# A change to a kernel

A Trainium2 kernel in raw Bass. Each change is traced through the code before it is run; then its result is given, and at the end why.

## The inputs

From the reference program:

~~~python
kernel_name = 'mk_adj_resnorm_d2_adj_r2_9b1f3f'
~~~

The reference program's inputs, by name, type and shape:

~~~text
x: float32 [8, 1024, 256]
adj: float32 [1024, 1024]
L0_gnn_W: float32 [256, 256]
L0_gnn_a: float32 [512, 1]
L0_gnn_beta: float32 [1]
L1_gnn_w3_w: float32 [256, 512]
L1_gnn_w3_b: float32 [256]
L1_gnn_u3_w: float32 [256, 256]
L1_gnn_u3_b: float32 [256]
L1_gnn_w4_w: float32 [256, 512]
L1_gnn_w4_b: float32 [256]
L1_gnn_w5_w: float32 [256, 512]
L1_gnn_w5_b: float32 [256]
L1_gnn_u5_w: float32 [256, 256]
L1_gnn_u5_b: float32 [256]
~~~

## The kernel

This version passes the check below. Parts that the changes do not touch are left out, as marked.

~~~python
from contextlib import ExitStack
import concourse.bass as bass
from concourse import mybir
F32 = mybir.dt.float32
F32R = mybir.dt.float32r
ALU = mybir.AluOpType
ACT = mybir.ActivationFunctionType
P = 128
BATCHES, NODES, FEAT = 8, 1024, 256
NT = NODES // P
KC = FEAT // P
HALF = 512
PER_BANK = HALF // P
HALVES = NODES // HALF
SLOPE, EPS = 0.2, 1e-5
LOWEST = -3.0e38
STEPS = 3
GROUP = NT // 2
EXT = FEAT + 2
def f32(ap):
    return ap.bitcast(F32)
def split_products(pairs):
    return [prod for w_hi, w_lo, m_hi, m_lo in pairs for prod in ((w_hi, m_hi), (w_hi, m_lo), (w_lo, m_hi))]
def attention_block(nc, x, adj, W, a, beta, x1_out, x1_hi_out, x1_lo_out):
    ctx = ExitStack()
    with ctx:
        def sb(name, shape, dt=F32):
            return ctx.enter_context(nc.sbuf_tensor(name, shape, dt))
        def sem(name):
            return ctx.enter_context(nc.semaphore(name))
# ... lines 31 to 40 left out
        beta_col = sb("beta_col", [P, 1])
        minus_half = sb("minus_half", [P, GROUP])
        x_in = sb("x_in", [P, NT, FEAT])
        x_res = sb("x_res", [P, NT, FEAT])
        xT_hi = sb("xT_hi", [P, KC, NODES], F32R)
        xT_lo = sb("xT_lo", [P, KC, NODES], F32R)
# ... lines 47 to 58 left out
        inv_sum = sb("inv_sum", [P, 2, NT])
        mixed = sb("mixed", [P, NT, FEAT])
        elu_neg = sb("elu_neg", [P, 2, GROUP * FEAT])
        stats = sb("stats", [P, 2, GROUP, 6])
        moments = sb("moments", [P, 2, GROUP, 2])
        var_eps = sb("var_eps", [P, 2, GROUP])
        rstd = sb("rstd", [P, 2, GROUP])
        x1 = sb("x1", [P, NT, FEAT])
        x1_hi = sb("x1_hi", [P, NT, FEAT], F32R)
        x1_lo = sb("x1_lo", [P, NT, FEAT], F32R)
        pT_bank = [[ctx.enter_context(nc.psum_tensor(f"pT_bank{k}{j}", [P, PER_BANK, P], F32))
                    for j in range(2)] for k in range(2)]
        mix_bank = [ctx.enter_context(nc.psum_tensor(f"mix_bank{k}", [P, HALF], F32)) for k in range(2)]
        prep_bank = [ctx.enter_context(nc.psum_tensor(f"prep_bank{k}", [P, HALF], F32)) for k in range(2)]
# ... lines 73 to 89 left out
        XT, ROW = 4, 2
        USES = XT + ROW + NT
        LOS = XT + NT
        def ahead(b, u, it, lead, following, stage):
            if it + lead < NT:
                stage(b, u, it + lead)
            elif following:
                stage(b + 1, 1 - u, it + lead - NT)
        def started(b, it):
            return it >= 2 or not (isinstance(b, int) and b == 0)
        def lo_count(r):
            return r + 1 if r < XT else XT if r < XT + ROW else r + 1 - ROW
        block = ctx.enter_context(nc.Block())
        @block.sync
        def _(sp):
            sp.dma_start(W_ext[:, :, 0:FEAT], W.rearrange("(k p) f -> p k f", p=P)).then_inc(weights_loaded, 16)
            sp.dma_start(a_row[:, :], a.rearrange("n o -> o n").to_broadcast([P, 2 * FEAT])).then_inc(weights_loaded, 16)
            sp.dma_start(beta_col[:, :], beta.rearrange("(o n) -> o n", o=1).to_broadcast([P, 1])).then_inc(weights_loaded, 16)
            def load_x(b, wait=True):
                if wait:
                    sp.wait_ge(prep_ready, USES * (b - 1) + XT)
                sp.dma_start(x_in[:, :, :], x_tiles[b]).then_inc(x_loaded, 16)
            def load_residual(b, wait=True):
                if wait:
                    sp.wait_ge(sum_ready, 2 * b)
                sp.dma_start(x_res[:, :, :], x_tiles[b]).then_inc(res_loaded, 16)
            def store(b, g):
                tiles = slice(g * GROUP, (g + 1) * GROUP)
                sp.wait_ge(x1_lo_ready, 2 * b + g + 1)
                for dst, src in ((x1_out, x1[:, tiles, :]), (x1_hi_out, f32(x1_hi[:, tiles, :])), (x1_lo_out, f32(x1_lo[:, tiles, :]))):
                    sp.dma_start(dst[b, :, tiles, :], src).then_inc(stored[g], 16)
            load_x(0, wait=False)
            sp.dma_start(adj_rows[:, :, :], adj.rearrange("(t p) m -> p t m", p=P)).then_inc(adj_loaded, 16)
            load_x(1)
            load_residual(0, wait=False)
            store(0, 0)
            with sp.Fori(1, BATCHES - 1) as b:
                load_x(b + 1)
                load_residual(b)
                store(b - 1, 1)
                store(b, 0)
            load_residual(BATCHES - 1)
            store(BATCHES - 2, 1)
            store(BATCHES - 1, 0)
            store(BATCHES - 1, 1)
            for g in range(2):
                sp.wait_ge(stored[g], 48 * BATCHES + 1)
        @block.tensor
        def _(pe):
            def prep(b, u, r):
                out = prep_bank[r % 2]
                if r >= 2 or not (isinstance(b, int) and b == 0):
                    pe.wait_ge(prep_hi, USES * b + r - 1)
                    lo = lo_count(r - 2) if r >= 2 else r - 1
                    pe.wait_ge(prep_lo, LOS * b + lo)
                    if r < 2:
                        pe.wait_ge(beta_h_ready, NT * b + r - 1)
                    elif r - 2 >= XT + ROW:
                        pe.wait_ge(beta_h_ready, NT * b + r - 2 - XT - ROW + 1)
                if r < XT:
                    if r == 0:
                        pe.wait_ge(x_loaded, 16 * b + 16)
                    k, half = divmod(r, HALVES)
                    for t in range(PER_BANK):
                        last = nc.tensor.transpose(out[:, t * P:(t + 1) * P],
                                                   x_in[:, half * PER_BANK + t, k * P:(k + 1) * P], ident[:, :])
                    last.then_inc(prep_ready, 1)
                    return
                if r == XT:
                    pe.wait_ge(prep_hi, USES * b + XT)
                    pe.wait_ge(prep_lo, LOS * b + XT)
                if r < XT + ROW:
                    cols = slice((r - XT) * HALF, (r - XT + 1) * HALF)
                    prods = split_products([(wa2_hi[:, k, :], wa2_lo[:, k, :], xT_hi[:, k, cols], xT_lo[:, k, cols])
                                            for k in range(KC)])
                    dst = out[:, :]
                else:
                    cols = slice((r - XT - ROW) * P, (r - XT - ROW + 1) * P)
                    prods = split_products([(xT_hi[:, k, cols], xT_lo[:, k, cols], W_hi[:, k, :], W_lo[:, k, :])
                                            for k in range(KC)])
                    dst = out[:, 0:EXT]
                for n, (w, m) in enumerate(prods):
                    last = nc.tensor.matmul(dst, w, m, start=(n == 0), stop=(n == len(prods) - 1))
                last.then_inc(prep_ready, 1)
            def turn_probs(b, u, it):
                pe.wait_ge(probs_ready, NT * b + it + 1)
                if started(b, it):
                    pe.wait_ge(pT_lo_ready, 2 * NT * b + 2 * it - 2)
                for j in range(2):
                    for t in range(PER_BANK):
                        cols = slice((j * PER_BANK + t) * P, (j * PER_BANK + t + 1) * P)
                        last = nc.tensor.matmul(pT_bank[it % 2][j][:, t, :], probs[it % 2][:, cols], ident[:, :],
                                                start=(t == 0), stop=False, is_transpose=True, skip_group_check=True)
                    last.then_inc(pT_ready, 1)
            def subtract_high(b, u, it):
                for j in range(2):
                    pe.wait_ge(pT_hi_ready, 2 * NT * b + 2 * it + j + 1)
                    nc.tensor.matmul(pT_bank[it % 2][j][:, :, :], minus_ident[:, :], pT_hi[it % 2][:, j * PER_BANK:(j + 1) * PER_BANK, :],
                                     start=False, stop=True, skip_group_check=True).then_inc(pT_rest, 1)
            def mix(b, u, it):
                if it == 0:
                    pe.wait_ge(prep_lo, LOS * b + LOS)
                pe.wait_ge(pT_lo_ready, 2 * NT * b + 2 * it + 2)
                if started(b, it):
                    pe.wait_ge(mixed_ready, NT * b + it - 1)
                prods = split_products([(pT_hi[it % 2][:, j, :], pT_lo[it % 2][:, j, :], h_hi[u][:, j, :], h_lo[u][:, j, :])
                                        for j in range(NT)])
                for n, (w, m) in enumerate(prods):
                    last = nc.tensor.matmul(mix_bank[it % 2][:, 0:FEAT], w, m, start=(n == 0), stop=(n == len(prods) - 1))
                last.then_inc(mix_ready, 1)
            def steps(b, u, its, following):
                for it in its:
                    ahead(b, u, it, 1, following, subtract_high)
                    mix(b, u, it)
                    ahead(b, u, it, 2, following, turn_probs)
                    if following and it >= 1:
                        prep(b + 1, 1 - u, 2 * it - 2)
                        prep(b + 1, 1 - u, 2 * it - 1)
            pe.wait_ge(ident_ready, 1)
            for r in range(USES):
                if r == XT:
                    pe.wait_ge(W_ready, 1)
                prep(0, 0, r)
            turn_probs(0, 0, 0)
            pe.wait_ge(minus_ready, 1)
            subtract_high(0, 0, 0)
            turn_probs(0, 0, 1)
            steps(0, 0, range(4), True)
            with pe.Fori(0, BATCHES // 2 - 1) as pair:
                for u in range(2):
                    steps(2 * pair + u, u, range(4, NT), True)
                    steps(2 * pair + u + 1, 1 - u, range(4), True)
            steps(BATCHES - 2, 0, range(4, NT), True)
            steps(BATCHES - 1, 1, range(NT), False)
        @block.scalar
        def _(act):
            def prep(b, u, r):
                act.wait_ge(prep_ready, USES * b + r + 1)
                src = prep_bank[r % 2]
                if r < XT:
                    k, half = divmod(r, HALVES)
                    nc.scalar.activation(xT_hi[:, k, half * HALF:(half + 1) * HALF], src[:, :], ACT.Copy).then_inc(prep_hi, 1)
                elif r < XT + ROW:
                    half = r - XT
                    nc.scalar.activation(s2_row[u][:, half * HALF:(half + 1) * HALF], src[:, :], ACT.Copy).then_inc(prep_hi, 1)
                else:
                    t = r - XT - ROW
                    nc.scalar.activation(h_hi[u][:, t, :], src[:, 0:FEAT], ACT.Copy).then_inc(prep_hi, 1)
                    nc.scalar.activation(beta_h[u][:, t, :], src[:, 0:FEAT], ACT.Copy, scale=beta_col[:, 0:1]).then_inc(beta_h_ready, 1)
            def score(b, u, it):
                act.wait_ge(prep_hi, USES * b + XT + ROW)
                act.wait_ge(prep_lo, LOS * b + XT + it + 1)
                if started(b, it):
                    act.wait_ge(probs_ready, NT * b + it - 1)
                nc.scalar.activation(logits[it % 2][:, :], s2_row[u][:, :], ACT.Identity,
                                     bias=s1[u][:, it:it + 1]).then_inc(logits_ready, 1)
            def exponentials(b, u, it):
                act.wait_ge(neg_max_ready, NT * b + it + 1)
                if started(b, it):
                    act.wait_ge(pT_ready, 2 * NT * b + 2 * it - 2)
                nc.scalar.activation(probs[it % 2][:, :], logits[it % 2][:, :], ACT.Exp, bias=neg_max[:, u, it:it + 1],
                                     accum_out=row_sum[:, u, it:it + 1]).then_inc(probs_ready, 1)
            def high_probs(b, u, it):
                if started(b, it):
                    act.wait_ge(mix_ready, NT * b + it - 1)
                for j in range(2):
                    act.wait_ge(pT_ready, 2 * NT * b + 2 * it + j + 1)
                    nc.scalar.activation(pT_hi[it % 2][:, j * PER_BANK:(j + 1) * PER_BANK, :], pT_bank[it % 2][j][:, :, :],
                                         ACT.Copy).then_inc(pT_hi_ready, 1)
            def low_probs(b, u, it):
                for j in range(2):
                    act.wait_ge(pT_rest, 2 * NT * b + 2 * it + j + 1)
                    nc.scalar.activation(pT_lo[it % 2][:, j * PER_BANK:(j + 1) * PER_BANK, :], pT_bank[it % 2][j][:, :, :],
                                         ACT.Copy).then_inc(pT_lo_ready, 1)
            def elu_exp(b, g):
                act.wait_ge(neg_ready, 2 * b + g + 1)
                nc.scalar.activation(elu_neg[:, g, :], elu_neg[:, g, :], ACT.Exp).then_inc(neg_exp_ready, 1)
            def steps(b, u, its, following, first=False):
                for it in its:
                    ahead(b, u, it, 1, following, low_probs)
                    ahead(b, u, it, 3, following, exponentials)
                    if it == 1 and not first:
                        elu_exp(b - 1, 1)
                    if it == 5:
                        elu_exp(b, 0)
                    ahead(b, u, it, 2, following, high_probs)
                    if following and it >= 1:
                        prep(b + 1, 1 - u, 2 * it - 2)
                        prep(b + 1, 1 - u, 2 * it - 1)
                    ahead(b, u, it, 4, following, score)
            act.wait_ge(weights_loaded, 48)
            for r in range(USES):
                prep(0, 0, r)
            score(0, 0, 0)
            score(0, 0, 1)
            exponentials(0, 0, 0)
            score(0, 0, 2)
            high_probs(0, 0, 0)
            exponentials(0, 0, 1)
            score(0, 0, 3)
            low_probs(0, 0, 0)
            exponentials(0, 0, 2)
            high_probs(0, 0, 1)
            steps(0, 0, range(4), True, first=True)
            with act.Fori(0, BATCHES // 2 - 1) as pair:
                for u in range(2):
                    steps(2 * pair + u, u, range(4, NT), True)
                    steps(2 * pair + u + 1, 1 - u, range(4), True)
            steps(BATCHES - 2, 0, range(4, NT), True)
            steps(BATCHES - 1, 1, range(NT), False)
            elu_exp(BATCHES - 1, 1)
        @block.vector
        def _(dve):
            def prep(b, u, r):
                if XT <= r < XT + ROW:
                    return
                src = prep_bank[r % 2]
                dve.wait_ge(prep_hi, USES * b + r + 1)
                if r < XT:
                    k, half = divmod(r, HALVES)
                    cols = slice(half * HALF, (half + 1) * HALF)
                    nc.vector.tensor_tensor(xT_lo[:, k, cols], src[:, :], f32(xT_hi[:, k, cols]), ALU.subtract).then_inc(prep_lo, 1)
                else:
                    t = r - XT - ROW
                    dve.wait_ge(beta_h_ready, NT * b + t + 1)
                    nc.vector.tensor_copy(s1[u][:, t:t + 1], src[:, FEAT:FEAT + 1])
                    nc.vector.tensor_tensor(h_lo[u][:, t, :], src[:, 0:FEAT], f32(h_hi[u][:, t, :]), ALU.subtract).then_inc(prep_lo, 1)
            def mask(b, u, it):
                dve.wait_ge(logits_ready, NT * b + it + 1)
                s = logits[it % 2][:, :]
                nc.vector.scalar_tensor_tensor(out=s, in0=s, scalar=SLOPE, in1=s, op0=ALU.mult, op1=ALU.max).then_inc(leaky, 1)
                dve.wait_ge(adj_loaded, 16)
                dve.wait_ge(leaky, NT * b + it + 1)
                nc.vector.tensor_tensor_reduce(logits[it % 2][:, :], logits[it % 2][:, :], adj_rows[:, it, :], 1.0, LOWEST,
                                               ALU.mult, ALU.max, row_max[:, u, it:it + 1]).then_inc(masked, 1)
                dve.wait_ge(masked, NT * b + it + 1)
                nc.vector.tensor_scalar(neg_max[:, u, it:it + 1], row_max[:, u, it:it + 1], -1.0, None,
                                        ALU.mult).then_inc(neg_max_ready, 1)
            def normalise_mix(b, u, it):
                dve.wait_ge(probs_ready, NT * b + it + 1)
                nc.vector.reciprocal(inv_sum[:, u, it:it + 1], row_sum[:, u, it:it + 1]).then_inc(inv_ready, 1)
                dve.wait_ge(inv_ready, NT * b + it + 1)
                dve.wait_ge(mix_ready, NT * b + it + 1)
                nc.vector.scalar_tensor_tensor(out=mixed[:, it, :], in0=mix_bank[it % 2][:, 0:FEAT],
                                               scalar=inv_sum[:, u, it:it + 1], in1=beta_h[u][:, it, :],
                                               op0=ALU.mult, op1=ALU.add).then_inc(mixed_ready, 1)
            def negative_part(b, g):
                dve.wait_ge(mixed_ready, NT * b + GROUP * (g + 1))
                nc.vector.tensor_scalar(elu_neg[:, g, :], mixed[:, g * GROUP:(g + 1) * GROUP, :].rearrange("p t f -> p (t f)"),
                                        0.0, None, ALU.min).then_inc(neg_ready, 1)
            def elu_and_moments(b, g):
                tiles = slice(g * GROUP, (g + 1) * GROUP)
                m = mixed[:, tiles, :].rearrange("p t f -> p (t f)")
                dve.wait_ge(neg_exp_ready, 2 * b + g + 1)
                nc.vector.scalar_tensor_tensor(out=m, in0=m, scalar=0.0, in1=elu_neg[:, g, :],
                                               op0=ALU.max, op1=ALU.add).then_inc(elu_ready, 1)
                dve.wait_ge(elu_ready, 2 * b + g + 1)
                dve.wait_ge(res_loaded, 16 * b + 16)
                nc.vector.scalar_tensor_tensor(out=m, in0=m, scalar=-1.0,
                                               in1=x_res[:, tiles, :].rearrange("p t f -> p (t f)"),
                                               op0=ALU.add, op1=ALU.add).then_inc(sum_ready, 1)
                dve.wait_ge(sum_ready, 2 * b + g + 1)
                for t in range(GROUP):
                    last = nc.vector.bn_stats(stats[:, g, t, :], mixed[:, g * GROUP + t, :])
                last.then_inc(stats_ready, 1)
                dve.wait_ge(adj_loaded, 16)
                dve.wait_ge(stats_ready, 2 * b + g + 1)
                for t in range(GROUP):
                    last = nc.vector.bn_aggr(moments[:, g, t, :], stats[:, g, t, :])
                last.then_inc(moments_ready, 1)
                dve.wait_ge(adj_loaded, 16)
                dve.wait_ge(moments_ready, 2 * b + g + 1)
                nc.vector.tensor_scalar(var_eps[:, g, :], moments[:, g, :, 1], EPS, None, ALU.add).then_inc(var_ready, 1)
            def normalise(b, g):
                tiles = slice(g * GROUP, (g + 1) * GROUP)
                dve.wait_ge(stored[g], 48 * b + 1)
                dve.wait_ge(rstd_ready, 2 * b + g + 1)
                for t in range(GROUP):
                    last = nc.vector.tensor_scalar(x1[:, g * GROUP + t, :], mixed[:, g * GROUP + t, :],
                                                   moments[:, g, t, 0:1], rstd[:, g, t:t + 1], ALU.subtract, ALU.mult)
                last.then_inc(x1_ready, 1)
                dve.wait_ge(x1_ready, 2 * b + g + 1)
                nc.vector.tensor_copy(x1_hi[:, tiles, :], x1[:, tiles, :]).then_inc(x1_hi_ready, 1)
            def steps(b, u, its, following, first=False):
                for it in its:
                    ahead(b, u, it, 3, following, mask)
                    if it >= 1:
                        normalise_mix(b, u, it - 1)
                    elif not first:
                        normalise_mix(b - 1, 1 - u, NT - 1)
                    if following and it >= 1:
                        prep(b + 1, 1 - u, 2 * it - 2)
                        prep(b + 1, 1 - u, 2 * it - 1)
                    if it == 4:
                        negative_part(b, 0)
                    if it == 0 and not first:
                        negative_part(b - 1, 1)
                    if it == 6:
                        elu_and_moments(b, 0)
                    if it == 7:
                        normalise(b, 0)
                    if it == 2 and not first:
                        elu_and_moments(b - 1, 1)
                    if it == 3 and not first:
                        normalise(b - 1, 1)
            for g in range(2):
                dve.sem_inc(stored[g], 1)
            dve.wait_ge(weights_loaded, 48)
            n = 0
            for k in range(KC):
                for c in range(2):
                    if n:
                        dve.wait_ge(wa_ready, n)
                    nc.vector.tensor_tensor_reduce(wa_scrap[:, :], W_ext[:, k, 0:FEAT], a_row[:, c * FEAT:(c + 1) * FEAT], 1.0, 0.0,
                                                   ALU.mult, ALU.add, W_ext[:, k, FEAT + c:FEAT + c + 1]).then_inc(wa_ready, 1)
                    n += 1
            dve.wait_ge(wa_ready, n)
            nc.vector.tensor_copy(W_hi[:, :, :], W_ext[:, :, :]).then_inc(W_hi_ready, 1)
            dve.wait_ge(W_hi_ready, 1)
            nc.vector.tensor_tensor(W_lo[:, :, :], W_ext[:, :, :], f32(W_hi[:, :, :]), ALU.subtract).then_inc(W_hi_ready, 1)
            dve.wait_ge(W_hi_ready, 2)
            for k in range(KC):
                nc.vector.tensor_copy(wa2_hi[:, k, :], f32(W_hi[:, k, FEAT + 1:EXT]).to_broadcast([P, P]))
                last = nc.vector.tensor_copy(wa2_lo[:, k, :], f32(W_lo[:, k, FEAT + 1:EXT]).to_broadcast([P, P]))
            last.then_inc(W_ready, 1)
            dve.wait_ge(ident_ready, 1)
            nc.vector.tensor_scalar(minus_ident[:, :], ident[:, :], -1.0, None, ALU.mult).then_inc(minus_ready, 1)
            for r in range(USES):
                prep(0, 0, r)
            for it in range(3):
                mask(0, 0, it)
            steps(0, 0, range(4), True, first=True)
            with dve.Fori(0, BATCHES // 2 - 1) as pair:
                for u in range(2):
                    steps(2 * pair + u, u, range(4, NT), True)
                    steps(2 * pair + u + 1, 1 - u, range(4), True)
            steps(BATCHES - 2, 0, range(4, NT), True)
            steps(BATCHES - 1, 1, range(NT), False)
            normalise_mix(BATCHES - 1, 1, NT - 1)
            negative_part(BATCHES - 1, 1)
            elu_and_moments(BATCHES - 1, 1)
            normalise(BATCHES - 1, 1)
        @block.gpsimd
        def _(pool):
            nc.gpsimd.memset(ident[:, :], 0.0).then_inc(ident_zero, 1)
            nc.gpsimd.memset(minus_half[:, :], -0.5).then_inc(ident_zero, 1)
            pool.wait_ge(ident_zero, 2)
            nc.gpsimd.affine_select(out=ident[:, :], in_=ident[:, :], compare_op=ALU.not_equal, fill=1.0, base=0,
                                    pattern=[[-1, P]], channel_multiplier=1).then_inc(ident_ready, 1)
            def group(b, g):
                tiles = slice(g * GROUP, (g + 1) * GROUP)
                pool.wait_ge(var_ready, 2 * b + g + 1)
                nc.gpsimd.tensor_tensor(rstd[:, g, :], var_eps[:, g, :], minus_half[:, :], ALU.pow).then_inc(rstd_ready, 1)
                pool.wait_ge(x1_hi_ready, 2 * b + g + 1)
                nc.gpsimd.tensor_tensor(x1_lo[:, tiles, :], x1[:, tiles, :], f32(x1_hi[:, tiles, :]),
                                        ALU.subtract).then_inc(x1_lo_ready, 1)
            with pool.Fori(0, BATCHES) as b:
                for g in range(2):
                    group(b, g)
def transposed_operands(nc, adj, w3_w, w4_w, w5_w, u3_w, u5_w, biases, ident, ident_r, adjT_hi, adjT_lo, gates_hi, gates_lo, bias):
    ctx = ExitStack()
    with ctx:
        def sb(name, shape, dt=F32):
            return ctx.enter_context(nc.sbuf_tensor(name, shape, dt))
        def sem(name):
            return ctx.enter_context(nc.semaphore(name))
# ... lines 456 to 459 left out
        bank = [ctx.enter_context(nc.psum_tensor(f"turn_bank{k}", [P, HALF], F32)) for k in range(4)]
# ... lines 461 to 464 left out
        MATS = len(square)
        block = ctx.enter_context(nc.Block())
        @block.sync
        def _(sp):
            for t in range(NT):
                sp.dma_start(adj_in[:, t, :], adj[t * P:(t + 1) * P, :]).then_inc(tile_loaded[t], 16)
        @block.gpsimd
        def _(pool):
            nc.gpsimd.memset(ident[:, :], 0.0).then_inc(zeroed, 1)
            pool.wait_ge(zeroed, 1)
            nc.gpsimd.affine_select(out=ident[:, :], in_=ident[:, :], compare_op=ALU.not_equal, fill=1.0, base=0,
                                    pattern=[[-1, P]], channel_multiplier=1).then_inc(ready_ident, 1)
        @block.tensor
        def _(pe):
            pe.wait_ge(ready_ident, 1)
            use = 0
            for m in range(MATS):
                pe.wait_ge(summed, m + 1)
                if use >= len(bank):
                    pe.wait_ge(turned_lo, use - len(bank) + 1)
                for k in range(KC):
                    for o in range(KC):
                        last = nc.tensor.transpose(bank[use % 4][:, k * FEAT + o * P:k * FEAT + (o + 1) * P],
                                                   square[m][:, o, k * P:(k + 1) * P], ident[:, :])
                last.then_inc(turned, 1)
                use += 1
            for t in range(NT):
                pe.wait_ge(tile_loaded[t], 16)
                for half in range(HALVES):
                    pe.wait_ge(turned_lo, use - len(bank) + 1)
                    for j in range(PER_BANK):
                        col = half * HALF + j * P
                        last = nc.tensor.transpose(bank[use % 4][:, j * P:(j + 1) * P], adj_in[:, t, col:col + P], ident[:, :])
                    last.then_inc(turned, 1)
                    use += 1
        def targets():
            for m in range(MATS):
                yield gates_hi[m][:, :, :], gates_lo[m][:, :, :], (0.5 if m == MATS - 1 else 1.0), "p (k n) -> p k n", KC
            for t in range(NT):
                for half in range(HALVES):
                    tiles = slice(half * PER_BANK, (half + 1) * PER_BANK)
                    yield adjT_hi[:, tiles, t * P:(t + 1) * P], adjT_lo[:, tiles, t * P:(t + 1) * P], 1.0, "p (k n) -> p k n", PER_BANK
        @block.scalar
        def _(act):
            for n, w in enumerate((w3_w, w4_w, w5_w)):
                act.dma_start(wide[n][:, :, :], w.rearrange("(k p) i -> p k i", p=P)).then_inc(loaded, 16)
            for dst, w in ((square[1], u3_w), (square[4], u5_w)):
                act.dma_start(dst[:, :, :], w.rearrange("(k p) i -> p k i", p=P)).then_inc(loaded, 16)
            for n, b in enumerate(biases):
                act.dma_start(bias_in[:, n, :], b.rearrange("(k p) -> p k", p=P), allow_slow_non_contiguous=True).then_inc(loaded, 16)
            for use, (hi, _lo, factor, pattern, k) in enumerate(targets()):
                act.wait_ge(turned, use + 1)
                nc.scalar.activation(hi, bank[use % 4][:, :].rearrange(pattern, k=k), ACT.Copy, scale=factor).then_inc(turned_hi, 1)
        @block.vector
        def _(dve):
            dve.wait_ge(loaded, 16 * 10)
            def halves(n):
                return wide[n][:, :, 0:FEAT], wide[n][:, :, FEAT:2 * FEAT]
            nc.vector.tensor_tensor(square[0][:, :, :], *halves(0), ALU.add).then_inc(summed, 1)
            nc.vector.tensor_tensor(square[2][:, :, :], *halves(1), ALU.add).then_inc(bias_sum, 1)
            dve.wait_ge(summed, 1)
            dve.wait_ge(bias_sum, 1)
            nc.vector.tensor_tensor(square[2][:, :, :], square[2][:, :, :], square[0][:, :, :], ALU.subtract).then_inc(summed, 2)
            nc.vector.tensor_tensor(square[3][:, :, :], *halves(2), ALU.add).then_inc(summed, 2)
            w3_b, u3_b, w4_b, w5_b, u5_b = (bias_in[:, n, :] for n in range(5))
            for n, (a, b) in enumerate(((w3_b, u3_b), (w4_b, u3_b), (w5_b, u5_b))):
                nc.vector.tensor_tensor(bias[:, n, :], a, b, ALU.add).then_inc(bias_sum, 1)
            dve.wait_ge(bias_sum, 4)
            nc.vector.tensor_scalar(bias[:, 0:2, :], bias[:, 0:2, :], 0.5, None, ALU.mult).then_inc(bias_ready, 1)
            dve.wait_ge(ready_ident, 1)
            nc.vector.tensor_copy(ident_r[:, :], ident[:, :]).then_inc(ident_r_ready, 1)
            for use, (hi, lo, factor, pattern, k) in enumerate(targets()):
                dve.wait_ge(turned_hi, use + 1)
                nc.vector.scalar_tensor_tensor(out=lo, in0=bank[use % 4][:, :].rearrange(pattern, k=k), scalar=factor,
                                               in1=f32(hi), op0=ALU.mult, op1=ALU.subtract).then_inc(turned_lo, 1)
def gated_block(nc, x1_in, x1_hi_in, x1_lo_in, out, ident, ident_r, adjT_hi, adjT_lo, gates_hi, gates_lo, bias):
    ctx = ExitStack()
    with ctx:
        def sb(name, shape, dt=F32):
            return ctx.enter_context(nc.sbuf_tensor(name, shape, dt))
        def sem(name):
            return ctx.enter_context(nc.semaphore(name))
# ... lines 547 to 564 left out
        lower = [ctx.enter_context(nc.psum_tensor(f"lower{k}", [P, HALF], F32)) for k in range(4)]
        upper = [ctx.enter_context(nc.psum_tensor(f"upper{k}", [P, HALF], F32)) for k in range(4)]
# ... lines 567 to 580 left out
        PAIRS, TURNS = BATCHES // 2, 2 * STEPS
        out_tiles = out.rearrange("b (t p) f -> b p t f", p=P)
        PIECES = [(c, o) for c in range(HALVES) for o in range(KC)]
        def half(c):
            return slice(c * HALF, (c + 1) * HALF)
        def chunk(k):
            return slice(k * P, (k + 1) * P)
        block = ctx.enter_context(nc.Block())
        @block.sync
        def _(sp):
            def load_state(pair, s, wait=True):
                if wait:
                    sp.wait_ge(adj_done, 4 * (TURNS * pair + s))
                b = 2 * pair + s
                sp.dma_start(f32(h_hi[:, :, :]), x1_hi_in[b]).then_inc(state_loaded, 16)
                sp.dma_start(f32(h_lo[:, :, :]), x1_lo_in[b]).then_inc(state_loaded, 16)
            def load_residual(b, wait=True):
                if wait:
                    sp.wait_ge(stored, 16 * b)
                sp.dma_start(result[:, :, :], x1_in[b]).then_inc(residual_loaded, 16)
            def store(b):
                sp.wait_ge(y_normal, b + 1)
                sp.dma_start(out_tiles[b], result[:, :, :]).then_inc(stored, 16)
            load_state(0, 0, wait=False)
            load_residual(0, wait=False)
            load_state(0, 1)
            with sp.Fori(0, PAIRS - 1) as pair:
                load_state(pair + 1, 0)
                store(2 * pair)
                load_residual(2 * pair + 1)
                load_state(pair + 1, 1)
                store(2 * pair + 1)
                load_residual(2 * pair + 2)
            store(BATCHES - 2)
            load_residual(BATCHES - 1)
            store(BATCHES - 1)
            sp.wait_ge(stored, 16 * BATCHES)
        @block.gpsimd
        def _(pool):
            nc.gpsimd.memset(minus_half[:, :], -0.5).then_inc(power_ready, 1)
            pool.wait_ge(power_ready, 1)
            with pool.Fori(0, BATCHES) as b:
                pool.wait_ge(y_var, b + 1)
                nc.gpsimd.tensor_tensor(rstd[:, :], var_eps[:, :], minus_half[:, :], ALU.pow).then_inc(y_rstd, 1)
        @block.tensor
        def _(pe):
            def neighbours(n, pair, step, c):
                for f in range(KC):
                    q = 2 * c + f
                    if not (isinstance(n, int) and n == 0):
                        pe.wait_ge(cand_ready, 4 * n - 4 + q + 1)
                    prods = [prod for m in range(NT) for prod in (
# ... lines 633 to 638 left out
            def turn_first(n, pair, s):
                for q, (c, k) in enumerate(PIECES):
                    if not (isinstance(n, int) and n == 0):
                        pe.wait_ge(r_ready, 4 * n - 4 + q + 1)
                    for t in range(PER_BANK):
                        dst = upper[q][:, t * P:(t + 1) * P]
                        nc.tensor.matmul(dst, h_hi[:, c * PER_BANK + t, chunk(k)], ident_r[:, :], start=(t == 0), stop=False,
                                         skip_group_check=True)
                        last = nc.tensor.matmul(dst, h_lo[:, c * PER_BANK + t, chunk(k)], ident_r[:, :], start=False, stop=True,
                                                skip_group_check=True)
                    last.then_inc(first_turned, 1)
            def turn_back(n, s, q):
# ... lines 651 to 656 left out
            def gate(bank_, prods, start, stop):
                for i, (w, m) in enumerate(prods):
                    last = nc.tensor.matmul(bank_, w, m, start=(start and i == 0), stop=(stop and i == len(prods) - 1),
                                            skip_group_check=True)
                return last
            def weights(g, o, hi, lo, cols):
                return split_products([(gates_hi[g][:, k, chunk(o)], gates_lo[g][:, k, chunk(o)], hi[:, k, cols], lo[:, k, cols])
                                       for k in range(KC)])
            def update(n, pair, step, s, c):
                for o in range(KC):
                    q = 2 * c + o
                    if not (isinstance(n, int) and n == 0) and step:
                        pe.wait_ge(r_ready, 4 * n - 4 + q + 1)
                    pe.wait_ge(hT_lo_ready[s], 4 * (STEPS * pair + step) + 4)
                    gate(upper[q][:, :], weights(U3, o, hT_hi[s], hT_lo[s], half(c)), True, False)
                    pe.wait_ge(aT_lo_ready, 4 * n + 2 * c + 2)
                    gate(upper[q][:, :], weights(W3, o, aT_hi, aT_lo, half(c)), False, True).then_inc(z_done, 1)
            def reset_gate(n, c):
                for o in range(KC):
                    q = 2 * c + o
                    pe.wait_ge(z_ready, 4 * n + q + 1)
                    gate(upper[q][:, :], weights(W43, o, aT_hi, aT_lo, half(c)), False, True).then_inc(r_done, 1)
            def candidate_neighbours(n, back, c):
                for o in range(KC):
                    q = 2 * c + o
                    if back is not None:
                        pe.wait_ge(back[0], back[1] + q + 1)
                    gate(lower[q][:, :], weights(W5, o, aT_hi, aT_lo, half(c)), True, False)
            def candidate_reset(n, c):
                pe.wait_ge(reset_lo_ready, 4 * n + 2 * c + 2)
                for o in range(KC):
                    gate(lower[2 * c + o][:, :], weights(U5, o, reset_hi, reset_lo, slice(0, HALF)), False, True).then_inc(cand_done, 1)
            def turn(pair, j, first=False):
                n = TURNS * pair + j
                step, s = divmod(j, 2)
# ... lines 692 to 699 left out
                back = None
                if not first:
                    pe.wait_ge(hT_ready, 4 * n)
                    back = (y_ready, 8 * pair - 4 if j == 0 else 8 * pair) if j in (0, TURNS - 1) else (h_lo_ready, 16 * pair + 4 * (j - 1))
                def back_half(c):
                    if not first:
                        pe.wait_ge(aT_lo_ready, 4 * n + 2 * c + 2)
                        for q in (2 * c, 2 * c + 1):
                            turn_back(n, 1 - s, q)
# ... lines 709 to 717 left out
                candidate_reset(n, 1)
            turn(0, 0, first=True)
            with pe.Fori(0, PAIRS - 1) as pair:
                for j in range(1, TURNS):
# ... lines 722 to 730 left out
        def _(act):
            def neighbours_hi(n, c):
                for f in range(KC):
                    q = 2 * c + f
                    act.wait_ge(adj_done, 4 * n + q + 1)
                    nc.scalar.activation(aT_hi[:, f, half(c)], lower[q][:, :], ACT.Copy).then_inc(aT_hi_ready, 1)
            def first_state(pair, s):
                for q, (c, k) in enumerate(PIECES):
                    act.wait_ge(first_turned, 8 * pair + 4 * s + q + 1)
                    nc.scalar.activation(hT[s][:, k, half(c)], upper[q][:, :], ACT.Copy).then_inc(hT_copied, 1)
                    nc.scalar.activation(hT_hi[s][:, k, half(c)], upper[q][:, :], ACT.Copy).then_inc(hT_hi_ready[s], 1)
            def state_hi(pair, j):
                n = TURNS * pair + j
                for q in range(4):
                    act.wait_ge(turned_back, 4 * n - 4 + q + 1)
                    nc.scalar.activation(h_hi[:, 2 * q:2 * q + 2, :], lower[q][:, :].rearrange("p (t f) -> p t f", t=2),
                                         ACT.Copy).then_inc(h_hi_ready, 1)
            def update(n, c):
                for o in range(KC):
                    q = 2 * c + o
                    act.wait_ge(z_done, 4 * n + q + 1)
                    nc.scalar.activation(z_tanh[:, o, half(c)], upper[q][:, :], ACT.Tanh, bias=bias[:, 0, o:o + 1],
                                         scale=0.5).then_inc(z_ready, 1)
# ... lines 754 to 775 left out
            def new_state_hi(n, s, c):
                for o in range(KC):
                    act.wait_ge(hT_ready, 4 * n + 2 * c + o + 1)
                    nc.scalar.activation(hT_hi[s][:, o, half(c)], hT[s][:, o, half(c)], ACT.Copy).then_inc(hT_hi_ready[s], 1)
            def turn(pair, j, first=False):
                n = TURNS * pair + j
                step, s = divmod(j, 2)
# ... lines 783 to 785 left out
                neighbours_hi(n, 1)
                if j not in (0, TURNS - 1):
                    state_hi(pair, j)
                update(n, 0)
# ... lines 790 to 808 left out
        def _(dve):
            def neighbours_lo(n, c):
                for f in range(KC):
                    q = 2 * c + f
                    dve.wait_ge(aT_hi_ready, 4 * n + q + 1)
                    nc.vector.tensor_tensor(aT_lo[:, f, half(c)], lower[q][:, :], f32(aT_hi[:, f, half(c)]),
                                            ALU.subtract).then_inc(aT_lo_ready, 1)
            def first_state_lo(pair, s):
                for q, (c, k) in enumerate(PIECES):
                    dve.wait_ge(hT_hi_ready[s], 4 * STEPS * pair + q + 1)
                    nc.vector.tensor_tensor(hT_lo[s][:, k, half(c)], upper[q][:, :], f32(hT_hi[s][:, k, half(c)]),
                                            ALU.subtract).then_inc(hT_lo_ready[s], 1)
            def state_lo(pair, j):
                for q in range(4):
                    dve.wait_ge(h_hi_ready, 16 * pair + 4 * (j - 1) + q + 1)
                    nc.vector.tensor_tensor(h_lo[:, 2 * q:2 * q + 2, :], lower[q][:, :].rearrange("p (t f) -> p t f", t=2),
                                            f32(h_hi[:, 2 * q:2 * q + 2, :]), ALU.subtract).then_inc(h_lo_ready, 1)
# ... lines 826 to 848 left out
            def new_state_lo(pair, step, s, c):
                for o in range(KC):
                    dve.wait_ge(hT_hi_ready[s], 4 * (STEPS * pair + step + 1) + 2 * c + o + 1)
                    nc.vector.tensor_tensor(hT_lo[s][:, o, half(c)], hT[s][:, o, half(c)], f32(hT_hi[s][:, o, half(c)]),
                                            ALU.subtract).then_inc(hT_lo_ready[s], 1)
            def add_residual(b, back):
                dve.wait_ge(residual_loaded, 16 * b + 16)
                for q in range(4):
                    tiles = slice(2 * q, 2 * q + 2)
                    dve.wait_ge(turned_back, back + q + 1)
                    nc.vector.tensor_tensor(result[:, tiles, :], lower[q][:, :].rearrange("p (t f) -> p t f", t=2),
                                            result[:, tiles, :], ALU.add).then_inc(y_ready, 1)
            def result_norm(b):
                for q in range(4):
# ... lines 863 to 873 left out
            def result_scale(b):
                dve.wait_ge(y_rstd, b + 1)
                for t in range(NT):
                    last = nc.vector.tensor_scalar(result[:, t, :], result[:, t, :], moments[:, t, 0:1], rstd[:, t:t + 1],
                                                   ALU.subtract, ALU.mult)
                last.then_inc(y_normal, 1)
            def turn(pair, j, first=False):
                n = TURNS * pair + j
                step, s = divmod(j, 2)
                b = None if first else 2 * pair - 1 if j == 0 else 2 * pair if j == TURNS - 1 else None
                neighbours_lo(n, 0)
                if step == 0:
                    first_state_lo(pair, s)
                neighbours_lo(n, 1)
                if b is not None:
                    add_residual(b, 4 * n - 4)
                elif not first:
                    state_lo(pair, j)
                reset_gate(n, s, 0)
                if b is not None:
                    result_norm(b)
                reset_gate(n, s, 1)
# ... lines 896 to 899 left out
                if step < STEPS - 1:
                    new_state_lo(pair, step, s, 1)
                if b is not None:
                    result_scale(b)
            turn(0, 0, first=True)
            with dve.Fori(0, PAIRS - 1) as pair:
                for j in range(1, TURNS):
                    turn(pair, j)
                turn(pair + 1, 0)
            for j in range(1, TURNS):
                turn(PAIRS - 1, j)
            add_residual(BATCHES - 1, 4 * (TURNS * PAIRS) - 4)
            result_norm(BATCHES - 1)
            result_scale(BATCHES - 1)
def graph_network(nc, x, adj, W, a, beta, w3_w, w3_b, u3_w, u3_b, w4_w, w4_b, w5_w, w5_b, u5_w, u5_b, out):
    shape = [BATCHES, P, NT, FEAT]
    x1, x1_hi, x1_lo = (nc.dram_tensor(name, shape, F32, kind="Internal").ap() for name in ("x1_rows", "x1_hi_rows", "x1_lo_rows"))
    attention_block(nc, x, adj, W, a, beta, x1, x1_hi, x1_lo)
    with ExitStack() as ctx:
        def sb(name, shape, dt=F32):
            return ctx.enter_context(nc.sbuf_tensor(name, shape, dt))
# ... lines 921 to 928 left out
_INS = ['x', 'adj', 'L0_gnn_W', 'L0_gnn_a', 'L0_gnn_beta', 'L1_gnn_w3_w', 'L1_gnn_w3_b', 'L1_gnn_u3_w', 'L1_gnn_u3_b',
        'L1_gnn_w4_w', 'L1_gnn_w4_b', 'L1_gnn_w5_w', 'L1_gnn_w5_b', 'L1_gnn_u5_w', 'L1_gnn_u5_b']
_OUTS = [((8, 1024, 256), 'float32')]
def kernel(**inputs):
# ... lines 933 to 938 left out
    for name in _INS:
        a = _np.ascontiguousarray(inputs[name])
        arrays[f"in_{name}_dram"] = a
        args.append(nc.dram_tensor(f"in_{name}_dram", a.shape, _mybir.dt.from_np(a.dtype), kind="ExternalInput").ap())
    for i, (shape, dtype) in enumerate(_OUTS):
        dt = _mybir.dt.from_np(_np.dtype(dtype))
        args.append(nc.dram_tensor(f"out_{i}_dram", shape, dt, kind="ExternalOutput").ap())
# ... lines 946 to 950 left out
~~~

## The check

Each version is built for the chip and then run in the instruction-level simulator with its race detector on. The run must end, and the outputs must be finite and agree with the reference within bounds. A version can fail by a data race, a semaphore race, a deadlock, NaN or inf, wrong values, a read of memory that it has not written, or a refusal by the build. The simulator fills memory that was never written with NaN and refuses most reads of bytes that still belong to an earlier tile. The race detector takes semaphore waits and drains, with what follows from them, as order. Queue order serves between TensorE's matmuls and transposes, except in the row-tile case below; on another engine it does not order a compute instruction's write after an earlier compute instruction's read, whatever the distance. It also counts as data races, when nothing orders them, two engines on one PSUM bank and 32-partition quadrant, reads included; two matmuls from different row tiles of one tiling mode into one bank and quadrant; and two Pool instructions in which different Q7 cores both read or both write the same 16 partitions, the cores being counted from each operand's start partition. A wait on an engine's compute instruction covers its earlier compute instructions. Most reads of SBUF or PSUM bytes last written under another tensor's name are refused, padding included.

## Change 1, to the kernel above

~~~diff
--- before.py
+++ after.py
@@ -122,12 +122,12 @@
             sp.dma_start(adj_rows[:, :, :], adj.rearrange("(t p) m -> p t m", p=P)).then_inc(adj_loaded, 16)
             load_x(1)
             load_residual(0, wait=False)
-            store(0, 0)
             with sp.Fori(1, BATCHES - 1) as b:
                 load_x(b + 1)
+                store(b - 1, 0)
                 load_residual(b)
                 store(b - 1, 1)
-                store(b, 0)
+            store(BATCHES - 2, 0)
             load_residual(BATCHES - 1)
             store(BATCHES - 2, 1)
             store(BATCHES - 1, 0)
@@ -202,9 +202,9 @@
                     ahead(b, u, it, 1, following, subtract_high)
                     mix(b, u, it)
                     ahead(b, u, it, 2, following, turn_probs)
-                    if following and it >= 1:
-                        prep(b + 1, 1 - u, 2 * it - 2)
-                        prep(b + 1, 1 - u, 2 * it - 1)
+                    if following and it < USES // 2:
+                        prep(b + 1, 1 - u, 2 * it)
+                        prep(b + 1, 1 - u, 2 * it + 1)
             pe.wait_ge(ident_ready, 1)
             for r in range(USES):
                 if r == XT:
@@ -214,12 +214,12 @@
             pe.wait_ge(minus_ready, 1)
             subtract_high(0, 0, 0)
             turn_probs(0, 0, 1)
-            steps(0, 0, range(4), True)
+            steps(0, 0, range(6), True)
             with pe.Fori(0, BATCHES // 2 - 1) as pair:
                 for u in range(2):
-                    steps(2 * pair + u, u, range(4, NT), True)
-                    steps(2 * pair + u + 1, 1 - u, range(4), True)
-            steps(BATCHES - 2, 0, range(4, NT), True)
+                    steps(2 * pair + u, u, range(6, NT), True)
+                    steps(2 * pair + u + 1, 1 - u, range(6), True)
+            steps(BATCHES - 2, 0, range(6, NT), True)
             steps(BATCHES - 1, 1, range(NT), False)
         @block.scalar
         def _(act):
@@ -267,16 +267,16 @@
             def steps(b, u, its, following, first=False):
                 for it in its:
                     ahead(b, u, it, 1, following, low_probs)
+                    ahead(b, u, it, 4, following, score)
                     ahead(b, u, it, 3, following, exponentials)
                     if it == 1 and not first:
                         elu_exp(b - 1, 1)
                     if it == 5:
                         elu_exp(b, 0)
                     ahead(b, u, it, 2, following, high_probs)
-                    if following and it >= 1:
-                        prep(b + 1, 1 - u, 2 * it - 2)
-                        prep(b + 1, 1 - u, 2 * it - 1)
-                    ahead(b, u, it, 4, following, score)
+                    if following and it < USES // 2:
+                        prep(b + 1, 1 - u, 2 * it)
+                        prep(b + 1, 1 - u, 2 * it + 1)
             act.wait_ge(weights_loaded, 48)
             for r in range(USES):
                 prep(0, 0, r)
@@ -290,12 +290,12 @@
             low_probs(0, 0, 0)
             exponentials(0, 0, 2)
             high_probs(0, 0, 1)
-            steps(0, 0, range(4), True, first=True)
+            steps(0, 0, range(6), True, first=True)
             with act.Fori(0, BATCHES // 2 - 1) as pair:
                 for u in range(2):
-                    steps(2 * pair + u, u, range(4, NT), True)
-                    steps(2 * pair + u + 1, 1 - u, range(4), True)
-            steps(BATCHES - 2, 0, range(4, NT), True)
+                    steps(2 * pair + u, u, range(6, NT), True)
+                    steps(2 * pair + u + 1, 1 - u, range(6), True)
+            steps(BATCHES - 2, 0, range(6, NT), True)
             steps(BATCHES - 1, 1, range(NT), False)
             elu_exp(BATCHES - 1, 1)
         @block.vector
@@ -337,17 +337,19 @@
                 dve.wait_ge(mixed_ready, NT * b + GROUP * (g + 1))
                 nc.vector.tensor_scalar(elu_neg[:, g, :], mixed[:, g * GROUP:(g + 1) * GROUP, :].rearrange("p t f -> p (t f)"),
                                         0.0, None, ALU.min).then_inc(neg_ready, 1)
-            def elu_and_moments(b, g):
-                tiles = slice(g * GROUP, (g + 1) * GROUP)
-                m = mixed[:, tiles, :].rearrange("p t f -> p (t f)")
+            def add_parts(b, g):
+                m = mixed[:, g * GROUP:(g + 1) * GROUP, :].rearrange("p t f -> p (t f)")
                 dve.wait_ge(neg_exp_ready, 2 * b + g + 1)
                 nc.vector.scalar_tensor_tensor(out=m, in0=m, scalar=0.0, in1=elu_neg[:, g, :],
                                                op0=ALU.max, op1=ALU.add).then_inc(elu_ready, 1)
+            def add_residual(b, g):
+                m = mixed[:, g * GROUP:(g + 1) * GROUP, :].rearrange("p t f -> p (t f)")
                 dve.wait_ge(elu_ready, 2 * b + g + 1)
                 dve.wait_ge(res_loaded, 16 * b + 16)
                 nc.vector.scalar_tensor_tensor(out=m, in0=m, scalar=-1.0,
-                                               in1=x_res[:, tiles, :].rearrange("p t f -> p (t f)"),
+                                               in1=x_res[:, g * GROUP:(g + 1) * GROUP, :].rearrange("p t f -> p (t f)"),
                                                op0=ALU.add, op1=ALU.add).then_inc(sum_ready, 1)
+            def take_moments(b, g):
                 dve.wait_ge(sum_ready, 2 * b + g + 1)
                 for t in range(GROUP):
                     last = nc.vector.bn_stats(stats[:, g, t, :], mixed[:, g * GROUP + t, :])
@@ -361,37 +363,48 @@
                 dve.wait_ge(moments_ready, 2 * b + g + 1)
                 nc.vector.tensor_scalar(var_eps[:, g, :], moments[:, g, :, 1], EPS, None, ALU.add).then_inc(var_ready, 1)
             def normalise(b, g):
-                tiles = slice(g * GROUP, (g + 1) * GROUP)
                 dve.wait_ge(stored[g], 48 * b + 1)
                 dve.wait_ge(rstd_ready, 2 * b + g + 1)
                 for t in range(GROUP):
                     last = nc.vector.tensor_scalar(x1[:, g * GROUP + t, :], mixed[:, g * GROUP + t, :],
                                                    moments[:, g, t, 0:1], rstd[:, g, t:t + 1], ALU.subtract, ALU.mult)
                 last.then_inc(x1_ready, 1)
+            def high_part(b, g):
+                tiles = slice(g * GROUP, (g + 1) * GROUP)
                 dve.wait_ge(x1_ready, 2 * b + g + 1)
                 nc.vector.tensor_copy(x1_hi[:, tiles, :], x1[:, tiles, :]).then_inc(x1_hi_ready, 1)
             def steps(b, u, its, following, first=False):
                 for it in its:
-                    ahead(b, u, it, 3, following, mask)
+                    if following and 1 <= it <= USES // 2:
+                        prep(b + 1, 1 - u, 2 * it - 2)
+                        prep(b + 1, 1 - u, 2 * it - 1)
+                    if not first:
+                        if it == 0:
+                            normalise(b - 1, 0)
+                            normalise_mix(b - 1, 1 - u, NT - 1)
+                            negative_part(b - 1, 1)
+                        if it == 1:
+                            high_part(b - 1, 0)
+                            add_parts(b - 1, 1)
+                        if it == 2:
+                            add_residual(b - 1, 1)
+                        if it == 3:
+                            take_moments(b - 1, 1)
+                        if it == 4:
+                            normalise(b - 1, 1)
+                        if it == 5:
+                            high_part(b - 1, 1)
                     if it >= 1:
                         normalise_mix(b, u, it - 1)
-                    elif not first:
-                        normalise_mix(b - 1, 1 - u, NT - 1)
-                    if following and it >= 1:
-                        prep(b + 1, 1 - u, 2 * it - 2)
-                        prep(b + 1, 1 - u, 2 * it - 1)
                     if it == 4:
                         negative_part(b, 0)
-                    if it == 0 and not first:
-                        negative_part(b - 1, 1)
+                    if it == 5:
+                        add_parts(b, 0)
                     if it == 6:
-                        elu_and_moments(b, 0)
+                        add_residual(b, 0)
                     if it == 7:
-                        normalise(b, 0)
-                    if it == 2 and not first:
-                        elu_and_moments(b - 1, 1)
-                    if it == 3 and not first:
-                        normalise(b - 1, 1)
+                        take_moments(b, 0)
+                    ahead(b, u, it, 4, following, mask)
             for g in range(2):
                 dve.sem_inc(stored[g], 1)
             dve.wait_ge(weights_loaded, 48)
@@ -416,19 +429,21 @@
             nc.vector.tensor_scalar(minus_ident[:, :], ident[:, :], -1.0, None, ALU.mult).then_inc(minus_ready, 1)
             for r in range(USES):
                 prep(0, 0, r)
-            for it in range(3):
+            for it in range(4):
                 mask(0, 0, it)
-            steps(0, 0, range(4), True, first=True)
+            steps(0, 0, range(6), True, first=True)
             with dve.Fori(0, BATCHES // 2 - 1) as pair:
                 for u in range(2):
-                    steps(2 * pair + u, u, range(4, NT), True)
-                    steps(2 * pair + u + 1, 1 - u, range(4), True)
-            steps(BATCHES - 2, 0, range(4, NT), True)
+                    steps(2 * pair + u, u, range(6, NT), True)
+                    steps(2 * pair + u + 1, 1 - u, range(6), True)
+            steps(BATCHES - 2, 0, range(6, NT), True)
             steps(BATCHES - 1, 1, range(NT), False)
+            normalise(BATCHES - 1, 0)
             normalise_mix(BATCHES - 1, 1, NT - 1)
             negative_part(BATCHES - 1, 1)
-            elu_and_moments(BATCHES - 1, 1)
-            normalise(BATCHES - 1, 1)
+            high_part(BATCHES - 1, 0)
+            for stage in (add_parts, add_residual, take_moments, normalise, high_part):
+                stage(BATCHES - 1, 1)
         @block.gpsimd
         def _(pool):
             nc.gpsimd.memset(ident[:, :], 0.0).then_inc(ident_zero, 1)
~~~

### Trace

1. Hunks in order.
   - sync: `store(b, 0)` moves from the end of trip b to after `load_x(b + 1)` of the next trip, as `store(b - 1, 0)`; `store(BATCHES - 2, 0)` follows the loop. Touches `x1*`, `stored[0]`.
   - tensor: `prep(b + 1, ...)` uses 2it, 2it+1 for it < 7, one step earlier; bodies split at 6. Touches `prep_bank`, `prep_ready`.
   - scalar: the same prep shift; `score` moves ahead of `exponentials`. Touches `logits`, `xT_hi`, `s2_row`, `h_hi`, `beta_h`.
   - vector: `elu_and_moments` becomes `add_parts`, `add_residual`, `take_moments`; `high_part` leaves `normalise`; these spread over steps. `mask` leads by 4 and comes last, with four masks in the prologue. Touches `mixed`, `x1`, `x1_hi`, `moments`.
   - All three engines: split 4 becomes 6.

2. Batch coverage. `steps(0, 0, range(6))`, then pair 0..2 runs (2p: 6,7), (2p+1: 0..5), (2p+1: 6,7), (2p+2: 0..5), then batch 6 steps 6,7 and batch 7 steps 0..7. Every (b, it) occurs once with u = b mod 2. USES = 14: PE and ACT take uses 0..13 at it 0..6, and DVE takes them at it 1..7. Complete.

3. Sync queue: can a store block a load that the store depends on? Trip b=1: `load_x(2)` waits `prep_ready` 18, reached at PE batch 0 it=1. `store(0,0)` waits `x1_lo_ready` 1, after `high_part(0,0)` at DVE batch 1 it=1. `load_residual(1)` waits `sum_ready` 2, from `add_residual(0,1)` at batch 1 it=2, and is needed by `add_residual(1,0)` at it=6. `store(0,1)` waits on `high_part(0,1)` at it=5. Trip 2: `load_x(3)` is needed only at batch 2 it=0. `load_x(2)` was issued before any store. Trip 6 has the same pattern; the tail is store(6,0), residual 7, store(6,1), store(7,0), store(7,1). No cycle, and `stored[g]` reaches 48*8+1.

4. Is `logits` overwritten too early? `score(it+4)` writes slot it%2 and waits `probs_ready >= NT*b + it + 3`, so `exponentials(it+2)`, the last reader of that slot, is done. The later `exponentials(it+3)` reads the other slot. In the prologue, score(3) waits `probs_ready` 2; exp(1) sits above it. Mask order 0,1,2,3 matches score order.

5. Does the tighter mask/score order deadlock? At step 0, ACT: low_probs(1), score(4) needing probs 3 (exp 2 issued earlier), exp(3) needing neg_max 4 (prologue mask 3) and `pT_ready` 4 (turn 1). DVE `mask(4)` needs score(4) only. Generally exp(it+3) needs `mask(it+3)`, at the end of DVE step it-1, which needs score from ACT step it-1 and mix(it-2). All of these are earlier.

6. Next-batch scores. ACT it=4 runs `score(b+1,0)`, waiting `prep_hi` +6 and `prep_lo` +5. ACT finished uses 0..7 by it=3; the fifth lo is use 6, which DVE runs first in it=4. DVE step 3 ends with mask(7), needing score(7) of ACT it=3. At it=5 score(b+1,1) needs use 7 (DVE it=4); it=6 needs use 8 and it=7 use 9, both DVE it=5. Each is met.

7. PE preps against DVE. it=0: use 0 waits prior hi USES*(b+1)-1, lo LOS*(b+1)-1 and beta NT*(b+1)-1, all three covering use 12 of the former batch, run by DVE at it=7. it=1: use 2 waits lo 1, DVE's first item of it=1. it=2: use 4 waits hi 4 and lo 4; lo 3 and 4 are uses 2,3 at DVE it=2, whose predecessor step needs only mix(0) and score(5). it=3: uses 6,7 wait hi 5,6 and lo 4. it=4: use 8 waits lo 5 and beta 1. it=6: use 12 waits lo 9 (use 10, DVE it=6). No PE step waits for a DVE item lying behind that PE step's own output. ACT preps follow the PE preps of the same it.

8. Single buffers `xT_hi`, `xT_lo`: written for b+1 from ACT it=0 on, while PE reads them for b in uses 4..13. Those ended at PE step b-1 it=6. ACT waits `prep_ready` USES*(b+1)+1, past every such matmul; DVE waits `prep_hi`. `x_in` reload still waits `prep_ready` +4.

9. Double buffers. `s2_row[1-u]` is written at ACT it=2; the scores of b-1 ended at step b-1 it=3, and intervening masks and waits order them. `beta_h[1-u][:,7]` is read by `normalise_mix(b-1,7)` at DVE step b it=0 and written by ACT use 13 at it=6. PE passed `mixed_ready` NT*b in mix(b,1) before issuing that use, so the chain is closed. `h_hi/h_lo[1-u]` are read by mix(b-1,7), before all PE preps that gate their rewrite.

10. `mixed` is single and is now read later. Does `normalise_mix(b,0)` overwrite tile 0 while `normalise(b-1,0)` still reads it? Both are on VectorE, where order on the queue is not enough for this check. `normalise(b-1,0)` runs at it=0. At it=1 `high_part(b-1,0)` executes `dve.wait_ge(x1_ready, 2*(b-1)+1)` before `normalise_mix(b,0)`. The increment is on the last of the four scalings and covers the earlier ones. For tiles 4..7, `normalise(b-1,1)` is at it=4, `high_part(b-1,1)` waits at it=5, then `normalise_mix(b,4)` writes. Both writes are ordered.

11. Split ELU. At it=0 `negative_part(b-1,1)` follows `normalise_mix(b-1,7)` and waits `mixed_ready` 8b. ACT `elu_exp(b-1,1)` at it=1 sits after exp(4), which needs mask(4) of DVE it=0; DVE `add_parts` at it=1 waits for it. For group 0: negative it=4, `elu_exp` it=5 after exp(b+1,0) (mask at DVE it=4), add_parts it=5, residual it=6, moments it=7. The waits on `neg_exp_ready`, `elu_ready`, `res_loaded`, `sum_ready`, stats and moments are all retained. Semaphore order (b-1,1) then (b,0) matches the counts.

12. Pool runs rstd(b,0), x1_lo(b,0), rstd(b,1), x1_lo(b,1). DVE supplies var(b,0) at it=7, high(b,0) at next it=1, var(b,1) it=3, high(b,1) it=5. The orders match. `moments[:,0]` is rewritten at it=7 after the `x1_ready` wait of it=1. `x1_hi` and `x1` rewrites follow `stored[g] >= 48b+1`, exactly the total of all prior stores; `normalise(b-1,0)` at batch b it=0 needs store(b-2,0), issued in trip b-1 without dependence on later work.

13. Ends. The first body uses `first=True` for it 0..5, so no batch -1 stage runs, while group 0 stages of batch 0 do. The DVE tail runs normalise(7,0), mix 7, negative(7,1), high(7,0), then the five stages of (7,1); ACT's last `elu_exp(7,1)` waits neg 16. PE batch 7 has no preps. Its mix(7,7) waits `mixed_ready` 62, from it=6.

14. PSUM. Bank sets are unchanged. Prep readers ACT then DVE remain chained by `prep_hi` and `beta_h_ready`, and the next writer waits for both. The final lines of the gated block are partly left out but untouched. The arithmetic is identical in operands and order. The riskiest new access is `normalise_mix(b,0)` over `mixed` after the late `normalise(b-1,0)`, closed by the `x1_ready` wait in `high_part`. No fault was met, so a pass is expected.

Verdict before the run: it passes the check (chance of passing: 92 in 100).

### Result

The version passed the check.

## Why change 1 passed

A near version deadlocked:

~~~text
DeadlockException: Deadlock detected!
simulate(): machine quiescent with 16 timeline(s) still parked — deadlock:
  Core 0: PE waits for SP, SP waits for PL, PL waits for DVE, DVE waits for ACT, ACT waits for PE.
  The program has branches, so an instruction said to be still to come may never run.
  Core 0: PE is stuck at I-825 (Matmult, kernel.py:154): x_loaded (Sem107) is 32 and must be >= 48. SP I-80 (DMACopy, kernel.py:111) would add 16, but comes 7 instructions after I-61, where SP is stuck.
  Core 0: SP is stuck at I-61 (DMACopy, kernel.py:120): x1_lo_ready (Sem136) is 0 and must be >= 1. PL I-4035 (TensorTensor, kernel.py:459) would add 1, but PL is stuck at it; 1 mor
~~~

From that version to this one:

~~~diff
--- before.py
+++ after.py
@@ -123,10 +123,10 @@
             load_x(1)
             load_residual(0, wait=False)
-            store(0, 0)
             with sp.Fori(1, BATCHES - 1) as b:
                 load_x(b + 1)
+                store(b - 1, 0)
                 load_residual(b)
                 store(b - 1, 1)
-                store(b, 0)
+            store(BATCHES - 2, 0)
             load_residual(BATCHES - 1)
             store(BATCHES - 2, 1)
~~~

The place most likely to hang is the in-order SP queue. `store(0, 0)` waits for `x1_lo_ready` 1, and therefore for `high_part(0, 0)`, which VectorE now runs in batch 1 at it=1, after `prep(2, ...)` for uses 0 and 1. Those uses need ScalarE's `prep_hi`, which needs TensorE's `prep(2, ...)` at batch 1, it=0. Use 0 of that prep waits `x_loaded >= 16 * 2 + 16 = 48`.

In this version, `load_x(b + 1)` at b=1 stands before `store(b - 1, 0)`, so the third x load is issued first. Its own wait, `prep_ready` 18, is met at batch 0, it=1.

The near version keeps `store(0, 0)` ahead of the loop. The message shows the result: `x_loaded` is 32 and must be 48, SP's load comes 7 instructions after the stuck store, and `x1_lo_ready` is 0. The printed cycle PE, SP, PL, DVE, ACT, PE matches the chain above. Pool's missing input is likely `x1_hi_ready`, since the message is cut there.

The deciding rule comes from the code and the message: a DMA whose wait is unmet holds back every later DMA on its queue. In the original kernel `store(0, 0)` before the loop was safe, because `normalise(b, 0)` made `x1_hi` at it=7 of the same batch, before any use of batch 2's x.

On a chip. No chip run of this version is shown, and a pass in the simulator leaves that open.

The trace in hindsight. The forecast was right. Step 3 decided it: `load_x(2)` precedes the store, and its waits 18, 1 and 2 recount correctly.

Step 7 has one false clause: DVE's it=1 step "needs only mix(0) and score(5)". That step also runs `add_parts(b - 1, 1)`, which waits `neg_exp_ready`, and the preps of uses 0 and 1, which wait `prep_hi`. Step 11 covers the first of these, and ScalarE's it=0 preps supply the second, so the conclusion stands.

The pass supports the late reads of `mixed` in step 10, ordered by the `x1_ready` wait before `normalise_mix`. No verdict step rested on a left-out line.

To carry over. When a producing stage is moved into the next batch, walk each in-order DMA queue and check that no store waiting on that stage stands before a load that the stage itself needs through the other engines.
